# A change to a kernel

A Trainium2 kernel in raw Bass. Each change is traced through the code before it is run; then its result is given, and at the end why.

## The inputs

From the reference program:

~~~python
kernel_name = 'mk_gnn_preln_d2_gnn_r16_14cde9'
~~~

The reference program's inputs, by name, type and shape:

~~~text
x: float32 [3125, 256]
src: int32 [103125]
dst: int32 [103125]
edge_type_16: int32 [103125]
L0_gnn_W1: float32 [256, 256]
L0_gnn_b1: float32 [256]
L0_gnn_W2: float32 [256, 256]
L0_gnn_b2: float32 [256]
L0_gnn_W3: float32 [256, 256]
L0_gnn_b3: float32 [256]
L1_gnn_relvectors: float32 [16, 256]
L1_gnn_w_ih: float32 [768, 256]
L1_gnn_w_hh: float32 [768, 256]
L1_gnn_b_ih: float32 [768]
L1_gnn_b_hh: float32 [768]
~~~

## The kernel

This version passes the check below. Parts that the changes do not touch are left out, as marked.

~~~python
from contextlib import ExitStack
import concourse.bass as bass
from concourse import mybir
ALU = mybir.AluOpType
ACT = mybir.ActivationFunctionType
AX_X = mybir.AxisListType.X
F32, F16, I32 = mybir.dt.float32, mybir.dt.float16, mybir.dt.int32
RMAX = bass.bass_isa.ReduceOp.max
P = 128
EPS = 1e-5
BANK = 512
QUARTERS = 4
SUPER = QUARTERS * P
WINDOW = 20
# ... lines 15 to 17 left out
REL_ROW = 96
PACK, PACK_BITS = 5, 6
STEP_LEAST, STEP_MOST = 2, 5
OFFSET_LOADS, WORDS_AT = (11, 8, 7, 7, 8), (2, 4, 6, 8)
# ... lines 22 to 24 left out
GROUP = 4
REL_STAGES = 4
EARLY = 21
# ... lines 28 to 31 left out
LOADS = 4
BLOCK = 32
class Count:
    def __init__(self, sem, by=1):
        self.sem, self.by, self.n = sem, by, 0
    def up(self):
        self.n += self.by
        return self.sem, self.by
# ... lines 40 to 46 stand in the diff
    T = -(-N // P)
    TAIL = N - (T - 1) * P
    NS = -(-E // SUPER)
    Q = -(-NS // P)
    FULL = E // SUPER
# ... lines 52 to 55 left out
    CW = (N + WINDOW) // 2 * 2
    HALVES = D // P
    G = 3 * D
    CHUNK = BANK
    NC = -(-N // CHUNK)
# ... lines 61 to 66 left out
    SP, PE, DVE, ACTE, POOL = nc.sync, nc.tensor, nc.vector, nc.scalar, nc.gpsimd
    def rows(t):
        return P if t < T - 1 else TAIL
    with ExitStack() as ctx:
        def sb(name, shape, dt):
            return ctx.enter_context(nc.sbuf_tensor(name, shape, dt))
        def sem(name):
            return ctx.enter_context(nc.semaphore(name))
        count = sb("count", [P, T, CW], F16)
        node_a = sb("node_a", [P, T, 2, D], F16)
        node_b = sb("node_b", [P, T, 2, D], F16)
        params = sb("params", [P, (2 * HALVES + 3) * D], F32)
        weight = [params[:, i * HALVES * D:(i + 1) * HALVES * D].rearrange("p (f d) -> p f d", f=HALVES) for i in range(2)]
        bias = [params[:, (2 * HALVES + i) * D:(2 * HALVES + i + 1) * D] for i in range(3)]
# ... lines 81 to 87 stand in the diff
        stats = sb("stats", [P, 2, 6], F32)
        moments = sb("moments", [P, T, 2], F32)
        rstd = sb("rstd", [P, T], F32)
# ... lines 91 to 95 left out
        bounds = sb("bounds", [P, 8], F32)
        scales = sb("scales", [P, 8], F32)
# ... lines 98 to 100 left out
        ps = ctx.enter_context(nc.psum_tensor("ps", [P, 8, BANK], F32))
# ... lines 102 to 131 left out
        def aside(t, n, first=0):
# ... lines 133 to 146 left out
        w_early = [aside(i, 2 * HALVES * D).bitcast(F32).rearrange("p (f d) -> p f d", f=HALVES) for i in range(2)]
# ... lines 148 to 157 left out
        def piece(of, n, dt=F16):
# ... lines 159 to 187 left out
        NEAR, FAR = 3, 4
        PAIRED = T // 2
# ... lines 190 to 214 left out
        AHEAD = len(x1_tile)
        NH_BANK, H_BANK, RZ_BANK, NI_BANK = 2, 3, (4, 5), 6
# ... lines 217 to 225 left out
        w_in = [sem(f"w{i}_in") for i in range(3)]
# ... lines 227 to 231 left out
        dve_seq, act_seq = Count(sem("dve_seq")), Count(sem("act_seq"))
# ... lines 233 to 543 left out
        STATE_LOADS = P // BLOCK
# ... lines 545 to 688 left out
        (win_done, win_written, counts_done, hist_due, degrees_done, factors_ready,
# ... lines 690 to 696 stand in the diff
        x_turned, x_turned_out, x_weighted, tail_cleared = (sem(n) for n in ("x_turned", "x_turned_out", "x_weighted", "tail_cleared"))
        x_centred = [sem(f"x_centred{i}") for i in range(2)]
        ranks_counted, counts_out, columns_read = sem("ranks_counted"), sem("counts_out"), sem("columns_read")
# ... lines 700 to 706 stand in the diff
            "sums_done", "sums_out", "conv_done", "conv_read", "node_scaled", "node_high", "node_ready"))
        pair_mixed, pair_high, pair_ready, far_stored = (sem(n) for n in ("pair_mixed", "pair_high", "pair_ready", "far_stored"))
        far_in = [sem(f"far_in{c}") for c in range(FAR)]
# ... lines 710 to 715 stand in the diff
        x_again = [sem(f"x_again{k}") for k in range(XS)]
        x1_out = [sem(f"x1_out{k}") for k in range(XS)]
        chunks = [0, NC - 1, *range(1, NC - 1)]
        tiles_of = {c: list(range(c * CHUNK // P, min((c + 1) * CHUNK // P, T))) for c in range(NC)}
        order = [t for c in chunks for t in tiles_of[c]]
        place = {t: i for i, t in enumerate(order)}
        done_before = [sum(len(tiles_of[c]) for c in chunks[:i]) for i in range(NC + 1)]
# ... lines 723 to 729 left out
        LATER_TURNS = 8
# ... lines 731 to 773 left out
        def early_dram(first, end):
            size = P * 2 * D
            return flat_dram[first * size:end * size].rearrange("(t p d) -> p t d", p=P, d=2 * D)
# ... lines 777 to 831 left out
        def beside_pe(beat):
# ... lines 833 to 859 left out
            t = beat - WEIGH_AT
# ... lines 861 to 867 stand in the diff
                    PE.wait_ge(table_ready, t - 2)
                for f in range(HALVES):
                    last = PE.matmul(weighed(t)[0:m, :], turned_x(t)[:, f, 0:m], w_early[0][:, f, :], start=(f == 0), stop=(f == HALVES - 1))
# ... lines 871 to 900 left out
        def loops(op, first=0, end=T, engine=DVE):
# ... lines 902 to 1005 left out
        def scale_dve(step):
            TOP = 16.0
            one = 1 << 23
            if step == 0:
# ... lines 1010 to 1013 left out
                DVE.tensor_scalar(bounds[:, 2:3], fours[:, 4:5], TOP, 4.0, ALU.max, ALU.mult).then_inc(*dve_seq.up())
            elif step == 1:
                DVE.wait_ge(*dve_seq.now)
                DVE.scalar_tensor_tensor(out=bounds[:, 1:2], in0=fours[:, 1:2], scalar=bounds[:, 0:1], in1=fours[:, 3:4],
# ... lines 1018 to 1024 stand in the diff
                                  ALU.bitwise_and).then_inc(*dve_seq.up())
            elif step == 4:
# ... lines 1027 to 1088 left out
        def beside_act(beat):
            if beat == 6:
                ACTE.wait_ge(small_in, 48)
# ... lines 1092 to 1098 stand in the diff
                m = rows(t)
                ACTE.wait_ge(x_summed, min(t // 6, XG) + 1)
                ACTE.activation(h1[0:m, t, :], h1[0:m, t, :], ACT.Identity, bias=moments[0:m, t, 0:1], scale=2.0).then_inc(x_centred[0], 1)
# ... lines 1102 to 1114 left out
            if 0 <= t < T:
# ... lines 1116 to 1119 left out
                if t == T - 1:
                    ACTE.activation(node_a[:, t, :, :].rearrange("p a d -> p (a d)").rearrange("p (k c) -> p k c", c=P),
                                    ident16[:, :].unsqueeze(1).to_broadcast([P, 2 * HALVES, P]), ACT.Copy, scale=0.0).then_inc(tail_cleared, 1)
# ... lines 1123 to 1130 stand in the diff
            SP.dma_start(xt[1][:, :], spread(convs[0][1])).then_inc(bias1_in, 16)
            def store(u):
                SP.wait_ge(node_ready, u + 1)
                SP.dma_start(early_dram(u, u + 1)[:, 0, :], staged[u % 2].rearrange("p a d -> p (a d)")).then_inc(early_stored[u % 2], 16)
# ... lines 1135 to 1147 left out
            for g, (first, end) in enumerate(RELOADS):
                for u in range(stored, end):
                    store(u)
# ... lines 1151 to 1162 stand in the diff
            SP.wait_ge(conv_done, T)
            for c in range(CHAPTERS):
# ... lines 1165 to 1171 left out
                first = min(n, FULL - g0 * GROUP)
                SP.dma_start(chapter_starts[:, c % 2, 0:first], dst[g0 * GROUP * SUPER:(g0 * GROUP + first) * SUPER].rearrange("(p s e) -> p s e", p=1, e=SUPER)[:, :, 0],
# ... lines 1174 to 1180 stand in the diff
            return h % AGG_RING, max(h - AGG_RING + 1, 0)
        LOW_ROWS = [(TAIL, slice(0, REL_ROW - TAIL)), (REL_ROW + R, slice(REL_ROW - TAIL, TAIL))]
        DOUBLED = REL_ROW + R + TAIL - (REL_ROW - TAIL)
# ... lines 1184 to 1187 left out
        def sums_pe(h, nodes, c, f, tail_rows, sources, first, last, ready_at, between):
            cols = min(CHUNK, N - c * CHUNK)
            b, read = sums_bank(h)
            if first and read:
                PE.wait_ge(sums_out, read)
            for n, t in enumerate(sources):
                k = P if t < T - 1 else tail_rows
                if ready_at is not None:
                    PE.wait_ge(*ready_at(t))
                parts = range(1 if k == DOUBLED else 2)
                if k == DOUBLED and ready_at is not None:
                    PE.wait_ge(tail_doubled, 32)
                    PE.wait_ge(low_moved, 32)
                    PE.wait_ge(rel_rows_free, 1)
                for part in parts:
                    done = PE.matmul(ps[:, b, 0:cols], nodes[0:k, t, part, f * P:(f + 1) * P],
                                     count[0:k, t, c * CHUNK:c * CHUNK + cols],
                                     start=(first and n == 0 and part == 0), stop=(last and t == sources[-1] and part == parts[-1]))
                if last and t == sources[-1]:
                    done.then_inc(sums_done, 1)
                between(n)
        def with_tail(h, tail_rows, sources):
            return [T - 1, *sources] if h % 2 and tail_rows != REL_ROW + R else [*sources, T - 1]
        LATE = tiles_of[chunks[-1]]
        SOON = [t for t in order if t != T - 1 and t not in LATE]
        def first_sums_pe(h0, nodes, tail_rows, ready_at, between):
            for f in range(HALVES):
                sums_pe(h0 + f, nodes, chunks[0], f, tail_rows, SOON, True, False, ready_at, nothing if f else between)
            for f in range(HALVES):
                sums_pe(h0 + f, nodes, chunks[0], f, tail_rows, with_tail(h0 + f, tail_rows, LATE), False, True, ready_at, nothing)
        def conv_pe(j, i, t, at_col, sums):
# ... lines 1219 to 1229 stand in the diff
            PE.wait_ge(win_written, NS)
            PE.wait_ge(chunk_looped, 1)
            for u in range(EARLY, T):
                m = rows(u)
                PE.wait_ge(conv_read, u - OUT_SLOTS + 1)
                for t in range(T):
# ... lines 1236 to 1259 stand in the diff
                paired_sums_pe(p, paired_sums_next_pe)
            for n in range(gru_before(2), T):
                gru_pe(n)
        def convs_pe(layer, h0, i):
            c = chunks[i]
# ... lines 1265 to 1271 stand in the diff
                      tuple(block_sums_b)]
# ... lines 1273 to 1275 left out
        def columns_of(p, half):
            return slice(p * FREED + half * CHUNK, p * FREED + (half + 1) * CHUNK)
        def block(p, half, odd):
            return count[:, odd:T - 1:2, columns_of(p, half)]
        T1, B11, B21, B22, T2, T3, T4 = range(NEAR + FAR)
        OF_BLOCK = {T1: (1, 0), B11: (0, 0), B21: (0, 1), B22: (0, 1), T2: (1, 0), T3: (1, 0), T4: (1, 1)}
# ... lines 1282 to 1295 stand in the diff
            if which in (T2, T3):
# ... lines 1297 to 1331 left out
        def last_tail_pe(p):
            PE.wait_ge(*block_out_at(p, "t3"))
            tail_pe(p, T3, 1, 1).then_inc(last_done, 1)
        def paired_sums_first_pe(p):
# ... lines 1336 to 1342 stand in the diff
            product_pe(p, B11, early, True, next_of_first)
            product_pe(p, T1, early, True, nothing)
            product_pe(p, B21, early, True, nothing)
            PE.wait_ge(far_in[T4 - NEAR], 16)
# ... lines 1347 to 1370 left out
        def paired_sums_next_pe(p):
# ... lines 1372 to 1388 left out
            PE.wait_ge(*block_out_at(p, "t1"))
            PE.wait_ge(*step_at(p, "s4"))
            product_pe(p, B22, every, False, nothing)
# ... lines 1392 to 1398 stand in the diff
            gru_pe(n + 5)
            PE.wait_ge(*block_out_at(p, "t2"))
            PE.wait_ge(*step_at(p, "s3"))
            product_pe(p, T3, every, False, nothing).then_inc(product_done, 1)
# ... lines 1403 to 1430 left out
        def block_dve(p, which):
            blocks_of = block_sums[p % 2]
            to, of, plus, after = {"t1": (BLOCK_22, T1, first_sum, T1), "c11": (BLOCK_11, B21, first_sum, B21),
                                   "t2": (BLOCK_12, T2, first_sum, T2), "c12": (BLOCK_12, B22, blocks_of[BLOCK_12], B22),
# ... lines 1435 to 1441 stand in the diff
                                     op0=ALU.mult, op1=ALU.add).then_inc(block_out, 1)
        def node_factor_dve(i):
            DVE.tensor_scalar(dscale[:, :], dinv[:, :], scales[:, i:i + 1], None, ALU.mult).then_inc(*dve_seq.up())
            DVE.wait_ge(*dve_seq.now)
        def relu_tiles_dve(layer, tiles, first, nodes_next):
            for n, t in enumerate([*tiles, None]):
                if n:
                    before, j = tiles[n - 1], first + n - 1
                    mb, kb = rows(before), before % 2
                if t is not None:
                    m, k = rows(t), t % 2
                    DVE.wait_ge(conv_done, first + n + 1)
                    if first + n >= 2:
                        DVE.wait_ge(node_scaled, first + n - 1)
                    DVE.scalar_tensor_tensor(out=work[k][0:m, :], in0=ps[0:m, 4 + (first + n) % 4, 0:D], scalar=dinv[0:m, t:t + 1],
                                             in1=bias[layer][0:m, :], op0=ALU.mult, op1=ALU.add).then_inc(conv_read, 1)
                if n:
                    DVE.wait_ge(node_high, j + 1)
                    DVE.tensor_tensor(nodes_next[0:mb, before, 1, :], scaled[kb][0:mb, :], nodes_next[0:mb, before, 0, :],
                                      ALU.subtract).then_inc(node_ready, 1)
                if t is not None:
                    DVE.wait_ge(conv_read, first + n + 1)
                    if first + n >= 2:
                        DVE.wait_ge(node_ready, first + n - 1)
                    DVE.tensor_scalar(scaled[k][0:m, :], work[k][0:m, :], 0.0, dscale[0:m, t:t + 1],
                                      ALU.max, ALU.mult).then_inc(node_scaled, 1)
        def layers_dve():
# ... lines 1469 to 1475 left out
# ... lines 1476 to 1489 stand in the diff
                norm_dve(i, c)
            last = tiles_of[chunks[-1]]
# ... lines 1492 to 1507 left out
            for p in range(1, 3):
# ... lines 1509 to 1524 left out
                block_dve(p, "c22")
                gru_tile_dve(gru_order, gru_before(p) - 1)
# ... lines 1527 to 1533 stand in the diff
                first_sums_dve(c // 2)
# ... lines 1535 to 1545 left out
        def pair_mix_dve(i):
# ... lines 1547 to 1550 left out
            DVE.tensor_tensor(pair[:, 4, :], pair[:, 3, :], pair[:, 0, :], ALU.subtract).then_inc(*dve_seq.up())
            DVE.wait_ge(*dve_seq.now)
# ... lines 1553 to 1561 stand in the diff
        def norm_dve(nth, c):
            tiles = tiles_of[c]
            cols = slice(tiles[0], tiles[-1] + 1)
            for t in tiles:
                n = place[t]
                m, k, j, slot = rows(t), t % 2, 2 * T + n, n % XS
# ... lines 1568 to 1603 left out
        def node_high_act(j, t, nodes_next):
            m, k = rows(t), t % 2
            ACTE.wait_ge(node_scaled, j + 1)
            ACTE.activation(nodes_next[0:m, t, 0, :], scaled[k][0:m, :], ACT.Copy).then_inc(node_high, 1)
        def sums_act(h, to, cols, inverse_scale):
            ACTE.wait_ge(sums_done, h + 1)
            ACTE.activation(to[:, 0:cols], ps[:, sums_bank(h)[0], 0:cols], ACT.Copy, scale=inverse_scale).then_inc(sums_out, 1)
# ... lines 1611 to 1630 stand in the diff
                sums_act(h0 + HALVES * i, agg[:, 0, :], cols, scales[:, 4:5])
# ... lines 1632 to 1657 left out
        def norm_act(c, between):
# ... lines 1659 to 1672 left out
            for i in of:
                if i >= 2:
                    ACTE.wait_ge(pair_ready, 2 * (i - 1))
                    ACTE.wait_ge(state_turned, place[2 * i - 3] + 1 if i > PAIRS_BEFORE_TAIL + 1 else place[T - 1] + 1)
                    ACTE.wait_ge(node_ready, 2 * T + 1)
                for t in (2 * i, 2 * i + 1):
                    ACTE.activation(shaped_tile(t), x_tile[place[t] % XS][:, :].rearrange("p (f d) -> p f d", f=HALVES), ACT.Relu, bias=newt[:, 1, t:t + 1],
# ... lines 1680 to 1700 stand in the diff
                t, slot = order[n], n % XS
                if n >= XS:
                    SP.wait_ge(x1_shaped, n - XS + 1)
                    SP.wait_ge(x1_out[slot], 16 * (n // XS))
                SP.dma_start(x_tile[slot][0:rows(t), :], x[t * P:t * P + rows(t), :]).then_inc(x_again[slot], 16)
            for n in range(XS):
# ... lines 1707 to 1713 stand in the diff
                                     mixed_dram.rearrange("i p (c a d) -> p c i a d", c=FAR, a=2)[:, which - NEAR, :, :, :]).then_inc(far_in[which - NEAR], 16)
                for t in tiles_of[c]:
# ... lines 1716 to 1792 left out
        sums = early(HALVES * N).rearrange("p (f n) -> p f n", f=HALVES)
# ... lines 1794 to 1858 left out
        def each_edge_block(f, layer=None, table=None, relations=False):
            def block(k, nth, ids):
                block_sp(k, ids, table, relations)
                block_dve(k)
                block_pool(k, layer, table, relations)
                block_pe(k, nth, f, layer, table, relations)
# ... lines 1865 to 2015 left out
def kernel(**inputs):
# ... lines 2017 to 2030 left out
    out = nc.dram_tensor("out_0", shape, mb.dt.float32, kind="ExternalOutput").ap()
# ... lines 2032 to 2040 stand in the diff
~~~

## The check

Each version is built for the chip and then run in the instruction-level simulator with its race detector on. The run must end, and the outputs must be finite and agree with the reference within bounds. A version can fail by a data race, a semaphore race, a deadlock, NaN or inf, wrong values, a read of memory that it has not written, or a refusal by the build. The simulator fills memory that was never written with NaN and refuses most reads of bytes that still belong to an earlier tile.

## Change 1, to the kernel above

~~~diff
--- before.py
+++ after.py
@@ -40,7 +40,7 @@
     @property
     def now(self):
         return self.sem, self.n
-def program(nc, x, src, dst, rel, convs, relvec, w_ih_t, w_hh_t, b_ih, b_hh, x1_dram, table_dram, mixed_dram, h_dram, out):
+def program(nc, x, src, dst, rel, convs, relvec, w_ih_t, w_hh_t, b_ih, b_hh, x1_dram, table_dram, mixed_dram, second_dram, h_dram, out):
     N, D = x.shape
     E = src.shape[0]
     R = relvec.shape[0]
@@ -81,7 +81,8 @@
         agg = sb("agg", [P, HALVES, CHUNK], F32)
         pair_a = sb("pair_a", [P, 8, P], F32)
         work, scaled = ([pair_a[:, 4 * i + 2 * k:4 * i + 2 * k + 2, :].rearrange("p a d -> p (a d)") for k in range(2)] for i in range(2))
-        xt = [sb(f"xt{i}", [P, D], F32) for i in range(2)]
+        xt_both = sb("xt", [P, 2, D], F32)
+        xt = [xt_both[:, i, :] for i in range(2)]
         ident = sb("ident", [P, P], F32)
         ident16 = sb("ident16", [P, P], F16)
         ones16 = sb("ones16", [P, 1], F16)
@@ -690,7 +691,7 @@
          table_high, table_ready, tile_looped, chunk_looped) = (sem(n) for n in (
              "win_done", "win_written", "counts_done", "hist_due", "degrees_done",
              "factors_ready", "table_high", "table_ready", "tile_looped", "chunk_looped"))
-        w_early_in, bias1_in, small_in = [sem(f"w_early_in{i}") for i in range(2)], sem("bias1_in"), sem("small_in")
+        w_nodes_in, bias1_in, small_in = [sem(f"w_nodes_in{i}") for i in range(2)], sem("bias1_in"), sem("small_in")
         rel_counted, rel_out, rel_placed = (sem(n) for n in ("rel_counted", "rel_out", "rel_placed"))
         rel_stored = [sem(f"rel_stored{k}") for k in range(REL_STAGES)]
         chapter_in = [sem(f"chapter_in{k}") for k in range(2)]
@@ -700,7 +701,7 @@
         tail_zeroed, tail_doubled, low_moved, rel_rows_free = (sem(n) for n in ("tail_zeroed", "tail_doubled", "low_moved", "rel_rows_free"))
         early_stored = [sem(f"early_stored{k}") for k in range(2)]
         RELOADS = [(first, min(first + 6, EARLY)) for first in range(0, EARLY, 6)]
-        early_in = [sem(f"early_in{g}") for g in range(len(RELOADS))]
+        nodes_in = [sem(f"nodes_in{g}") for g in range(len(RELOADS))]
         abs_made, abs_summed, small_maxed, small_reduced, scales_ready = (sem(n) for n in (
             "abs_made", "abs_summed", "small_maxed", "small_reduced", "scales_ready"))
         sums_done, sums_out, conv_done, conv_read, node_scaled, node_high, node_ready = (sem(n) for n in (
@@ -710,6 +711,7 @@
         first_summed, product_done, last_done, rest_done, rest_out, first_out, block_out, step_made = (sem(n) for n in (
             "first_summed", "product_done", "last_done", "rest_done", "rest_out", "first_out", "block_out", "step_made"))
         rel_cleared, rel_again, rel_high, rel_table = (sem(n) for n in ("rel_cleared", "rel_again", "rel_high", "rel_table"))
+        parts_low = sem("parts_low")
         x1_added, norm_ready, x1_shaped = sem("x1_added"), sem("norm_ready"), sem("x1_shaped")
         x_tile = [xt[0][:, :], xt[1][:, :], weight[1][:, 0, :], weight[1][:, 1, :]]
         XS = len(x_tile)
@@ -861,7 +863,7 @@
             if 0 <= t < T:
                 m = rows(t)
                 if t == 0:
-                    PE.wait_ge(w_early_in[0], 16)
+                    PE.wait_ge(w_nodes_in[0], 16)
                     PE.wait_ge(x_turned_out, T)
                     PE.wait_ge(root_due.sem, 2)
                 elif t >= 3:
@@ -1018,7 +1020,8 @@
                                          op0=ALU.mult, op1=ALU.add).then_inc(*dve_seq.up())
             elif step == 2:
                 DVE.wait_ge(*dve_seq.now)
-                DVE.tensor_scalar(bounds[:, 0:2], bounds[:, 0:2], 1.0, None, ALU.max).then_inc(*dve_seq.up())
+                DVE.tensor_scalar(bounds[:, 0:1], bounds[:, 0:1], 1.0, 4.0, ALU.max, ALU.mult).then_inc(*dve_seq.up())
+                DVE.tensor_scalar(bounds[:, 1:2], bounds[:, 1:2], 1.0, None, ALU.max).then_inc(*dve_seq.up())
             elif step == 3:
                 DVE.wait_ge(*dve_seq.now)
                 DVE.tensor_scalar(bounds[:, 4:7].bitcast(I32), bounds[:, 0:3].bitcast(I32), 0x7F800000, None,
@@ -1092,7 +1095,7 @@
                 ACTE.activation(small_abs, small_early, ACT.Abs).then_inc(abs_made, 1)
             if beat in (4, 5):
                 i = beat - 4
-                ACTE.wait_ge(w_early_in[i], 16)
+                ACTE.wait_ge(w_nodes_in[i], 16)
                 ACTE.activation(agg[:, i, :].rearrange("p (f d) -> p f d", f=HALVES), w_early[i], ACT.Abs).then_inc(abs_made, 1)
             t = beat - CENTRE_AT
             if 0 <= t < T and t % 2 == 0:
@@ -1123,8 +1126,8 @@
                     ACTE.wait_ge(tail_cleared, 1)
                 ACTE.activation(node_a[0:m, t, 0, :], weighed(t)[0:m, :], ACT.Copy, scale=newt[0:m, 0, t:t + 1]).then_inc(table_high, 1)
         def build_sp():
-            SP.dma_start(w_early[0], convs[0][0].rearrange("(f p) d -> p f d", p=P)).then_inc(w_early_in[0], 16)
-            SP.dma_start(w_early[1], convs[1][0].rearrange("(f p) d -> p f d", p=P)).then_inc(w_early_in[1], 16)
+            SP.dma_start(w_early[0], convs[0][0].rearrange("(f p) d -> p f d", p=P)).then_inc(w_nodes_in[0], 16)
+            SP.dma_start(w_early[1], convs[1][0].rearrange("(f p) d -> p f d", p=P)).then_inc(w_nodes_in[1], 16)
             for i in range(2):
                 SP.dma_start(bias_early[:, i, :], convs[i][1].rearrange("(p f) -> p f", p=P)).then_inc(small_in, 16)
             SP.dma_start(rel_early, relvec.rearrange("r d -> (r d)").rearrange("(p d) -> p d", p=P)).then_inc(small_in, 16)
@@ -1151,12 +1154,10 @@
                 stored = max(stored, end)
                 for k in range(2):
                     SP.wait_ge(early_stored[k], 16 * len(range(k, end, 2)))
-                SP.dma_start(node_b[:, first:end, :, :].rearrange("p t a d -> p t (a d)"), early_dram(first, end)).then_inc(early_in[g], 16)
-            for i in (1, 0):
-                SP.dma_start(weight[i], convs[i or 2][0].rearrange("(f p) d -> p f d", p=P)).then_inc(w_in[i or 2], 16)
+                SP.dma_start(node_b[:, first:end, :, :].rearrange("p t a d -> p t (a d)"), early_dram(first, end)).then_inc(nodes_in[g], 16)
+            SP.dma_start(weight[1], convs[1][0].rearrange("(f p) d -> p f d", p=P)).then_inc(w_in[1], 16)
             for i in (1, 2):
                 SP.dma_start(bias[i], spread(convs[i][1])).then_inc(biases_in, 16)
-            SP.dma_start(xt[0][REL_ROW:REL_ROW + R, :], relvec).then_inc(rel_again, 16)
             def rel_rows_of(b, g0, g1):
                 first = b // 2 * 2 * WINDOW + b % 2
                 return rel_dram[g0:g1, first:first + 2 * R - 1:2, b * WINDOW:(b + 1) * WINDOW].rearrange("g r k -> r g k")
@@ -1174,7 +1175,7 @@
                              allow_slow_non_contiguous=True).then_inc(chapter_in[c % 2], 16)
                 if first < n:
                     SP.dma_start(chapter_starts[:, c % 2, first:n], dst[FULL * SUPER:FULL * SUPER + 1].rearrange("(p e) -> p e", p=1)).then_inc(chapter_in[c % 2], 16)
-        H_LAYER = HALVES * NC
+        H_THIRD = HALVES * 3
         PAIRS_BEFORE_TAIL = 2
         CONVS_AT = 3
         def sums_bank(h):
@@ -1219,11 +1220,11 @@
             m, b = rows(t), 4 + j % 4
             PE.wait_ge(conv_read, j - 3)
             for f in range(HALVES):
-                done = PE.matmul(ps[0:m, b, 0:D], sums[:, f, at_col:at_col + m], weight[i % 2][:, f, :], start=(f == 0),
+                done = PE.matmul(ps[0:m, b, 0:D], sums[f][:, at_col:at_col + m], weight[i % 2][:, f, :], start=(f == 0),
                                  stop=(f == HALVES - 1))
             done.then_inc(conv_done, 1)
         def first_ready(t):
-            return (early_in[t // 6], 16) if t < EARLY else (node_ready, t + 1)
+            return (nodes_in[t // 6], 16) if t < EARLY else (node_ready, t + 1)
         def nothing(n):
             pass
         def layers_pe():
@@ -1236,24 +1237,30 @@
                     last = PE.matmul(out_slot(u)[0:m, :], count[:, t, u * P:u * P + m], node_a[:, t, :, :].rearrange("p a d -> p (a d)"),
                                      start=(t == 0), stop=(t == T - 1))
                 last.then_inc(conv_done, 1)
-            def last_convs(layer):
-                def between(n):
-                    if n == CONVS_AT:
-                        convs_pe(layer, (layer - 1) * H_LAYER, NC - 1)
-                return between
-            for layer, nodes in ((1, node_b), (2, node_a)):
-                h0 = (layer - 1) * H_LAYER
-                tail_rows = REL_ROW if layer == 1 else DOUBLED
-                for i, c in enumerate(chunks):
-                    if layer == 2 and i == 0:
-                        first_sums_pe(h0, nodes, DOUBLED, lambda t: (node_ready, T + place[t] + 1), last_convs(1))
-                        continue
-                    for f in range(HALVES):
-                        h, ready_at = h0 + HALVES * i + f, None if i or f else first_ready
-                        sources = range(T - 1) if ready_at is None else [t for t in order if t != T - 1]
-                        sums_pe(h, nodes, c, f, tail_rows, with_tail(h, tail_rows, sources), True, True, ready_at, nothing)
-                        if f == 0 and i:
-                            convs_pe(layer, h0, i - 1)
+            def last_convs(n):
+                if n == CONVS_AT:
+                    half_convs_pe(PAIRS_OUT[-1], 1)
+            for i, c in enumerate(PLAIN):
+                for f in range(HALVES):
+                    h, ready_at = HALVES * i + f, None if i or f else first_ready
+                    sources = range(T - 1) if ready_at is None else [t for t in order if t != T - 1]
+                    sums_pe(h, node_b, c, f, REL_ROW, with_tail(h, REL_ROW, sources), True, True, ready_at, nothing)
+                    if f == 0 and i:
+                        convs_pe(1, 0, i - 1)
+            for p in PAIRS_OUT:
+                second_sums_pe(p)
+            for i, c in enumerate(chunks):
+                if i == 0:
+                    PE.wait_ge(*second_taken_at(PAIRS_OUT[-1], "c21"))
+                    first_sums_pe(H_THIRD, node_a, DOUBLED, lambda t: (node_ready, T + place[t] + 1), last_convs)
+                    continue
+                if c // 2 in PAIRS_OUT:
+                    PE.wait_ge(*second_step_at("a21" if c % 2 else "a12", c // 2))
+                for f in range(HALVES):
+                    h = H_THIRD + HALVES * i + f
+                    sums_pe(h, node_a, c, f, DOUBLED, with_tail(h, DOUBLED, range(T - 1)), True, True, None, nothing)
+                    if f == 0:
+                        convs_pe(2, H_THIRD, i - 1)
             PE.wait_ge(rel_placed, NS)
             paired_sums_pe(0, paired_sums_first_pe)
             for p in range(1, 3):
@@ -1265,7 +1272,7 @@
             PE.wait_ge(sums_out, h0 + HALVES * (i + 1))
             PE.wait_ge(w_in[layer], 16)
             for t in tiles_of[c]:
-                conv_pe(layer * T + place[t], layer, t, t * P - c * CHUNK, agg)
+                conv_pe(layer * T + place[t], layer, t, t * P - c * CHUNK, [agg[:, f, :] for f in range(HALVES)])
         gru_order = [*range(0, 8), T - 1, *range(8, T - 1)]
         first_sum, rest_sum = far_stage.rearrange("p c a d -> p (c a d)").bitcast(F32), pair_b[:, 0:2, :]
         block_sums = [(agg[:, 0, :], agg[:, 1, :], *(weight[f].rearrange("p f d -> p (f d)") for f in range(2))),
@@ -1282,14 +1289,190 @@
         PRODUCTS = [(T1, B11, B21, T4, T2, B22, T3), (B11, T1, B21, T2, B22, T4, T3)]
         BLOCKS_OUT = ("t1", "c11", "t2", "c12", "t3", "c21", "c22")
         STEPS = ("s2", "s4", "s3")
+        PLAIN, PAIRS_OUT = chunks[:3], (1, 2)
+        SECOND_PRODUCTS = (T1, B21, B11, T4, T2, B22, T3)
+        TAKEN, ADDED = ("t1", "c11", "c21"), ("c11", "c12", "tail", "b22", "c21", "c22")
+        SECOND_STEPS = [("s1", 1), ("s1", 2), ("s2", 1), ("s4", 1), ("s3", 1), ("s2", 2), ("s4", 2), ("y", 1), ("a12", 1), ("a21", 1),
+                        ("s3", 2), ("y", 2), ("a12", 2), ("a21", 2)]
+        second_11, second_12 = agg[:, 0, :], agg[:, 1, :]
+        second_21, second_22 = xt_both[:, :, :].rearrange("p a d -> p (a d)"), weight[0].rearrange("p f d -> p (f d)")
+        SLOT_P, SLOT_Q = 18, 12
+        PARTS, PART_PAIRS = 4, PAIRED // 4
+        PART_TILES = 2 * PART_PAIRS
+        PARTS_AT, HIGHS_AT = 10, (4, 16)
+        def tiles_a(first):
+            return node_a[:, first:first + PART_TILES, :, :].rearrange("p t a d -> p (t a d)")
+        def slot(first):
+            return tiles_a(first).rearrange("p (i a d) -> p i a d", a=2, d=P)
+        def second_place(p, which):
+            if p == 1:
+                return slot(SLOT_P if which in (T1, T2) else SLOT_Q)
+            if which in (T1, T2):
+                return slot(SLOT_P)
+            f = 1 if which == T4 else 0
+            return node_b[:, 0:T - 1:2, :, f * P:(f + 1) * P]
+        def second_table(p, which, i, part):
+            if which in (B11, B21, B22):
+                odd, f = int(which != B11), int(which == B22)
+                return node_b[:, 2 * i + odd, part, f * P:(f + 1) * P]
+            return second_place(p, which)[:, i, part, :]
+        SECOND_IN = {(1, T1): (nodes_in[0], 32), (1, T2): (nodes_in[0], 48), (2, T1): (nodes_in[0], 64), (2, T2): (nodes_in[0], 80),
+                     (1, T4): (nodes_in[1], 32), (1, T3): (nodes_in[1], 48), (2, T4): (nodes_in[2], 48), (2, T3): (nodes_in[3], 48)}
+        PART_ORDER = (T1, T3, T4, T2)
+        part_sums = tiles_a(PARTS_AT).bitcast(F32).rearrange("p (c n) -> p c n", c=4)
+        part_f16 = [tiles_a(first).rearrange("p (c i a d) -> p c i a d", c=4, a=2, d=P) for first in HIGHS_AT]
+        def second_product_at(p, which):
+            return product_done, 7 * (p - 1) + SECOND_PRODUCTS.index(which) + 1
+        def second_taken_at(p, which):
+            return first_out, 3 * (p - 1) + TAKEN.index(which) + 1
+        def second_added_at(p, which):
+            return block_out, 6 * (p - 1) + ADDED.index(which) + 1
+        def second_step_at(which, p):
+            return step_made, SECOND_STEPS.index((which, p)) + 1
+        SECOND_BANK = {T1: 0, T4: 0, B21: 1, B22: 1, B11: 2, T2: 2, T3: 2}
+        TAIL_SUMS = 3
+        def second_product_pe(p, which, start, tail_of):
+            half, odd = OF_BLOCK[which]
+            to = ps[:, SECOND_BANK[which], :]
+            for i in range(PAIRED):
+                for part in range(2):
+                    done = PE.matmul(to, second_table(p, which, i, part), count[:, 2 * i + odd, columns_of(p, half)],
+                                     start=(start and i == 0 and part == 0), stop=False, skip_group_check=True)
+            return second_tail_pe(p, to, *tail_of, False) if tail_of else done
+        def second_tail_pe(p, to, f, half, start):
+            for part in range(2):
+                done = PE.matmul(to, node_b[0:REL_ROW, T - 1, part, f * P:(f + 1) * P], count[0:REL_ROW, T - 1, columns_of(p, half)],
+                                 start=(start and part == 0), stop=(part == 1), skip_group_check=True)
+            return done
+        def second_sums_pe(p):
+            PE.wait_ge(*SECOND_IN[p, T1])
+            PE.wait_ge(*second_step_at("s1", p))
+            if p == 1:
+                PE.wait_ge(sums_out, 4)
+            else:
+                PE.wait_ge(*second_taken_at(p - 1, "c21"))
+            second_product_pe(p, T1, True, None).then_inc(product_done, 1)
+            if p == 1:
+                convs_pe(1, 0, 2)
+            else:
+                half_convs_pe(p - 1, 1)
+                PE.wait_ge(*second_added_at(p - 1, "b22"))
+            second_product_pe(p, B21, True, (0, 0)).then_inc(product_done, 1)
+            if p > 1:
+                PE.wait_ge(*second_added_at(p - 1, "c22"))
+            second_product_pe(p, B11, True, None).then_inc(product_done, 1)
+            second_tail_pe(p, ps[:, TAIL_SUMS, :], 1, 1, True)
+            PE.wait_ge(*SECOND_IN[p, T4])
+            PE.wait_ge(*second_taken_at(p, "t1"))
+            second_product_pe(p, T4, True, (0, 1)).then_inc(product_done, 1)
+            PE.wait_ge(*SECOND_IN[p, T2])
+            PE.wait_ge(*second_step_at("s2", p))
+            PE.wait_ge(*second_added_at(p, "c11"))
+            second_product_pe(p, T2, False, None).then_inc(product_done, 1)
+            PE.wait_ge(*second_taken_at(p, "c11"))
+            PE.wait_ge(*second_step_at("s4", p))
+            second_product_pe(p, B22, True, (1, 0)).then_inc(product_done, 1)
+            PE.wait_ge(*SECOND_IN[p, T3])
+            PE.wait_ge(*second_step_at("s3", p))
+            PE.wait_ge(*second_added_at(p, "c12"))
+            second_product_pe(p, T3, False, None).then_inc(product_done, 1)
+            half_convs_pe(p, 0)
+        def half_convs_pe(p, half):
+            c = 2 * p + half
+            PE.wait_ge(*second_added_at(p, "c22" if half else "b22"))
+            PE.wait_ge(w_in[1], 16)
+            for t in tiles_of[c]:
+                conv_pe(T + place[t], 1, t, t * P - c * CHUNK, [second_21, second_22] if half else [second_11, second_12])
+        def parts_dve(b):
+            tiles = slice(b * PART_TILES, (b + 1) * PART_TILES)
+            if b:
+                DVE.wait_ge(parts_low, b)
+            for g, (first, end) in enumerate(RELOADS):
+                if first < tiles.stop and end > tiles.start:
+                    DVE.wait_ge(nodes_in[g], 16)
+            if tiles.stop > EARLY:
+                DVE.wait_ge(node_ready, T)
+            for odd in range(2):
+                of = node_b[:, tiles.start + odd:tiles.stop:2, :, :].rearrange("p i a (f d) -> p i a f d", f=HALVES)
+                to = part_sums[:, 2 * odd:2 * odd + 2, :].rearrange("p f (i d) -> p i f d", i=PART_PAIRS)
+                DVE.tensor_tensor(to, of[:, :, 0, :, :], of[:, :, 1, :, :], ALU.add).then_inc(*dve_seq.up())
+            b11, b12, b21, b22 = (part_sums[:, c, :] for c in range(4))
+            DVE.wait_ge(*dve_seq.now)
+            DVE.tensor_tensor(b11, b12, b11, ALU.subtract).then_inc(*dve_seq.up())
+            DVE.tensor_tensor(b12, b12, b22, ALU.subtract).then_inc(*dve_seq.up())
+            DVE.wait_ge(*dve_seq.now)
+            DVE.tensor_tensor(b22, b22, b11, ALU.subtract).then_inc(*dve_seq.up())
+            DVE.wait_ge(*dve_seq.now)
+            DVE.tensor_tensor(b21, b21, b22, ALU.subtract).then_inc(pair_mixed, 1)
+        def part_stored_at(b):
+            return early_stored[b % 2], 16 * (len(range(b % 2, EARLY, 2)) + b // 2 + 1)
+        def parts_rows(b, part):
+            return part_f16[b % 2][:, :, :, part, :].rearrange("p c i d -> p (c i) d")
+        def parts_low_dve(b):
+            DVE.wait_ge(pair_high, b + 1)
+            DVE.tensor_tensor(parts_rows(b, 1), part_sums.rearrange("p c (i d) -> p (c i) d", d=P), parts_rows(b, 0), ALU.subtract).then_inc(parts_low, 1)
+        def parts_high_act(b):
+            ACTE.wait_ge(pair_mixed, b + 1)
+            if b >= 2:
+                ACTE.wait_ge(*part_stored_at(b - 2))
+            ACTE.activation(parts_rows(b, 0), part_sums.rearrange("p c (i d) -> p (c i) d", d=P), ACT.Copy).then_inc(pair_high, 1)
+        def parts_store_act(b):
+            ACTE.wait_ge(parts_low, b + 1)
+            size = PART_PAIRS * 2 * P
+            ACTE.dma_start(second_dram[:, :, b * size:(b + 1) * size].rearrange("c p n -> p c n"),
+                           part_f16[b % 2].rearrange("p c i a d -> p c (i a d)")).then_inc(early_stored[b % 2], 16)
+        def second_load_act(p, which):
+            to = second_place(p, which)
+            of = second_dram[PART_ORDER.index(which), :, :].rearrange("p (i a d) -> p i a d", a=2, d=P)
+            if (p, which) in ((2, T4), (2, T3)):
+                for part in range(2):
+                    ACTE.dma_start(to[:, :, part, :], of[:, :, part, :]).then_inc(SECOND_IN[p, which][0], 16)
+            else:
+                ACTE.dma_start(to, of).then_inc(SECOND_IN[p, which][0], 16)
+        def second_take_act(p, which):
+            to, of = {"t1": (second_22, T1), "c11": (second_11, B21), "c21": (second_21, T4)}[which]
+            ACTE.wait_ge(*second_product_at(p, of))
+            if which == "c11":
+                ACTE.wait_ge(conv_done, T + done_before[chunks.index(2 * p - 1 if p == 1 else 2 * p - 2) + 1])
+            elif p == 1:
+                ACTE.wait_ge(conv_read, T)
+            else:
+                ACTE.wait_ge(conv_done, T + done_before[chunks.index(2 * p - 1) + 1])
+            ACTE.activation(to, ps[:, SECOND_BANK[of], :], ACT.Copy, scale=scales[:, 3:4]).then_inc(first_out, 1)
+        def second_step_dve(which, p):
+            a11, y, x, a22 = block(p, 0, 0), block(p, 0, 1), block(p, 1, 0), block(p, 1, 1)
+            to, of, op = {"s1": (x, a22, ALU.add), "s2": (x, a11, ALU.subtract), "s4": (y, x, ALU.subtract), "s3": (x, a22, ALU.subtract),
+                          "y": (y, x, ALU.add), "a12": (y, a22, ALU.add), "a21": (x, a11, ALU.add)}[which]
+            n = SECOND_STEPS.index((which, p))
+            if which == "s1":
+                DVE.wait_ge(conv_done, T)
+                DVE.wait_ge(tile_looped, EARLY)
+                DVE.wait_ge(*dve_seq.now)
+            else:
+                DVE.wait_ge(*second_product_at(p, {"s2": T1, "s4": B21, "s3": T2}.get(which, T3)))
+            if n:
+                DVE.wait_ge(step_made, n)
+            DVE.tensor_tensor(to, to, of, op).then_inc(step_made, 1)
+        def second_add_dve(p, which):
+            to, bank, plus, after = {"c11": (second_11, SECOND_BANK[B11], second_11, B11), "c12": (second_12, SECOND_BANK[T2], second_22, T2),
+                                     "tail": (second_22, TAIL_SUMS, second_22, T4), "b22": (second_12, SECOND_BANK[B22], second_12, B22),
+                                     "c21": (second_21, SECOND_BANK[T3], second_21, T3), "c22": (second_22, SECOND_BANK[T3], second_22, T3)}[which]
+            DVE.wait_ge(*second_product_at(p, after))
+            DVE.wait_ge(*second_taken_at(p, {"c11": "c11", "c21": "c21"}.get(which, "t1")))
+            if which == "c12":
+                DVE.wait_ge(conv_done, T + done_before[chunks.index(2 * p - 1 if p == 1 else 2 * p - 2) + 1])
+            if which in ("tail", "b22", "c22"):
+                DVE.wait_ge(*second_added_at(p, {"tail": "c12", "b22": "c12", "c22": "tail"}[which]))
+            DVE.scalar_tensor_tensor(out=to, in0=ps[:, bank, :], scalar=scales[:, 3:4], in1=plus,
+                                     op0=ALU.mult, op1=ALU.add).then_inc(block_out, 1)
         def product_at(p, which):
             if which == "last":
                 return last_done, p + 1
-            return product_done, 7 * p + PRODUCTS[p > 0].index(which) + 1
+            return product_done, 14 + 7 * p + PRODUCTS[p > 0].index(which) + 1
         def block_out_at(p, which):
-            return block_out, 7 * p + BLOCKS_OUT.index(which) + 1
+            return block_out, 12 + 7 * p + BLOCKS_OUT.index(which) + 1
         def step_at(p, which):
-            return step_made, 3 * p + STEPS.index(which) + 1
+            return step_made, 14 + 3 * p + STEPS.index(which) + 1
         def bank_of(p, which):
             if which in (T1, B22):
                 return 1
@@ -1336,7 +1519,7 @@
             early, late = range(EARLY_PAIRS), range(EARLY_PAIRS, PAIRED)
             def next_of_first(n):
                 if n == CONVS_AT:
-                    convs_pe(2, H_LAYER, NC - 1)
+                    convs_pe(2, H_THIRD, NC - 1)
                 if n + 1 < EARLY_PAIRS:
                     PE.wait_ge(pair_ready, 2 * (n + 2))
             PE.wait_ge(pair_ready, 2)
@@ -1392,7 +1575,7 @@
             tail_pe(p, B22, 1, 0).then_inc(product_done, 1)
             gru_pe(n + 2)
             gru_pe(n + 3)
-            PE.wait_ge(first_out, p + 1)
+            PE.wait_ge(first_out, 6 + p + 1)
             product_pe(p, T4, every, True, nothing)
             tail_pe(p, T4, 0, 1).then_inc(product_done, 1)
             gru_pe(n + 4)
@@ -1435,7 +1618,7 @@
                                    "t3": (BLOCK_21, T3, first_sum, T3), "c21": (BLOCK_21, T4, blocks_of[BLOCK_21], T4),
                                    "c22": (BLOCK_22, T3, blocks_of[BLOCK_22], "last")}[which]
             DVE.wait_ge(*product_at(p, after))
-            DVE.wait_ge(first_out, p + 1)
+            DVE.wait_ge(first_out, 6 + p + 1)
             if which in ("c12", "c21", "c22"):
                 DVE.wait_ge(*block_out_at(p, {"c12": "t2", "c21": "t3", "c22": "t1"}[which]))
             DVE.scalar_tensor_tensor(out=blocks_of[to], in0=ps[:, bank_of(p, of), :], scalar=scales[:, 5:6], in1=plus,
@@ -1476,14 +1659,45 @@
             DVE.wait_ge(node_scaled, T)
             node_factor_dve(1)
             DVE.wait_ge(biases_in, 32)
-            for i, c in enumerate(chunks):
-                relu_tiles_dve(1, tiles_of[c], T + done_before[i], node_a)
+            def relu_chunk(c):
+                relu_tiles_dve(1, tiles_of[c], T + done_before[chunks.index(c)], node_a)
+            for b in range(2):
+                parts_dve(b)
+                second_step_dve("s1", b + 1)
+                parts_low_dve(b)
+            parts_dve(2)
+            parts_low_dve(2)
+            relu_chunk(PLAIN[0])
+            parts_dve(3)
+            parts_low_dve(3)
+            relu_chunk(PLAIN[1])
+            for p in PAIRS_OUT:
+                second_step_dve("s2", p)
+                relu_chunk(PLAIN[2] if p == 1 else 2 * p - 1)
+                second_step_dve("s4", p)
+                if p == 2:
+                    second_step_dve("y", 1)
+                second_add_dve(p, "c11")
+                if p == 2:
+                    second_step_dve("a12", 1)
+                    second_step_dve("a21", 1)
+                second_add_dve(p, "c12")
+                second_step_dve("s3", p)
+                second_add_dve(p, "tail")
+                second_add_dve(p, "b22")
+                second_add_dve(p, "c21")
+                second_add_dve(p, "c22")
+                relu_chunk(2 * p)
+            relu_chunk(2 * PAIRS_OUT[-1] + 1)
             relation = slice(REL_ROW, REL_ROW + R)
             DVE.wait_ge(conv_done, 2 * T)
             DVE.memset(node_b[:, T - 1, :, :], 0.0).then_inc(rel_cleared, 1)
+            second_step_dve("y", 2)
             DVE.wait_ge(rel_high, 1)
             DVE.scalar_tensor_tensor(out=node_b[relation, T - 1, 1, :], in0=xt[0][relation, :], scalar=scales[relation, 2:3],
                                      in1=node_b[relation, T - 1, 0, :], op0=ALU.mult, op1=ALU.subtract).then_inc(rel_table, 1)
+            second_step_dve("a12", 2)
+            second_step_dve("a21", 2)
             for i, c in enumerate(chunks):
                 if i + 1 < NC:
                     loops_dve(i, c)
@@ -1527,7 +1741,7 @@
             for n in range(gru_before(2), T):
                 gru_tile_dve(gru_order, n)
         def loops_dve(i, c):
-            DVE.wait_ge(sums_done, H_LAYER + HALVES * (i + 1))
+            DVE.wait_ge(sums_done, H_THIRD + HALVES * (i + 1))
             loops(ALU.subtract, tiles_of[c][0], tiles_of[c][-1] + 1).then_inc(chunk_looped, 1)
             if c % 2:
                 DVE.wait_ge(chunk_looped, 2 + i)
@@ -1553,9 +1767,9 @@
             DVE.tensor_tensor(pair[:, 6, :], pair[:, 2, :], pair[:, 4, :], ALU.subtract).then_inc(pair_mixed, 1)
         def pair_low_dve(i):
             pair, to = pairs[i % 2], far_of(i)
-            DVE.wait_ge(pair_high, 2 * i + 1)
+            DVE.wait_ge(pair_high, PARTS + 2 * i + 1)
             DVE.tensor_tensor(near[:, :, i, 1, :], pair[:, 0:NEAR, :], near[:, :, i, 0, :], ALU.subtract).then_inc(pair_ready, 1)
-            DVE.wait_ge(pair_high, 2 * i + 2)
+            DVE.wait_ge(pair_high, PARTS + 2 * i + 2)
             DVE.tensor_tensor(to[:, :, 1, :], pair[:, NEAR:NEAR + FAR, :], to[:, :, 0, :], ALU.subtract).then_inc(pair_ready, 1)
         def far_of(i):
             return far_stage if i < EARLY_PAIRS else far[:, :, i, :, :]
@@ -1611,20 +1825,53 @@
         def layers_act():
             for u in range(EARLY, T):
                 out_shape_act(u)
-            for i, c in enumerate(chunks):
-                if i:
-                    for t in tiles_of[chunks[i - 1]]:
-                        node_high_act(T + place[t], t, node_a)
+            def highs(c):
+                for t in tiles_of[c]:
+                    node_high_act(T + place[t], t, node_a)
+            def sums_of(i, f):
+                if i and f == 0:
                     ACTE.wait_ge(conv_done, T + done_before[i])
-                for f in range(HALVES):
-                    sums_act(HALVES * i + f, agg[:, f, :], min(CHUNK, N - c * CHUNK), scales[:, 3:4])
-            for t in tiles_of[chunks[NC - 1]]:
-                node_high_act(T + place[t], t, node_a)
+                sums_act(HALVES * i + f, agg[:, f, :], min(CHUNK, N - chunks[i] * CHUNK), scales[:, 3:4])
+            parts_high_act(0)
+            parts_store_act(0)
+            sums_of(0, 0)
+            for b in (1, 2):
+                parts_high_act(b)
+                parts_store_act(b)
+            sums_of(0, 1)
+            highs(PLAIN[0])
+            for f in range(HALVES):
+                sums_of(1, f)
+            parts_high_act(3)
+            parts_store_act(3)
+            sums_of(2, 0)
+            highs(PLAIN[1])
+            for b in range(PARTS - 2, PARTS):
+                ACTE.wait_ge(*part_stored_at(b))
+            second_load_act(1, T1)
+            second_load_act(1, T4)
+            sums_of(2, 1)
+            second_load_act(2, T4)
+            for p in PAIRS_OUT:
+                second_take_act(p, "t1")
+                second_load_act(p, T2)
+                highs(PLAIN[2] if p == 1 else 2 * p - 1)
+                second_take_act(p, "c11")
+                if p == 2:
+                    ACTE.wait_ge(*second_product_at(p, B11))
+                    second_load_act(p, T3)
+                second_take_act(p, "c21")
+                if p == 1:
+                    second_load_act(p, T3)
+                    ACTE.wait_ge(*second_product_at(p, T2))
+                    second_load_act(p + 1, T1)
+                highs(2 * p)
+            highs(2 * PAIRS_OUT[-1] + 1)
             relation = slice(REL_ROW, REL_ROW + R)
             ACTE.wait_ge(rel_cleared, 1)
             ACTE.wait_ge(rel_again, 16)
             ACTE.activation(node_b[relation, T - 1, 0, :], xt[0][relation, :], ACT.Copy, scale=scales[relation, 2:3]).then_inc(rel_high, 1)
-            h0 = H_LAYER
+            h0 = H_THIRD
             for i, c in enumerate(chunks):
                 cols = min(CHUNK, N - c * CHUNK)
                 ACTE.wait_ge(conv_done, 2 * T + done_before[i])
@@ -1680,21 +1927,24 @@
                                     scale=newt[:, 0, t:t + 1]).then_inc(x1_shaped, 1)
             for i in of:
                 pair = pairs[i % 2]
-                ACTE.wait_ge(pair_mixed, i + 1)
+                ACTE.wait_ge(pair_mixed, PARTS + i + 1)
                 ACTE.activation(near[:, :, i, 0, :], pair[:, 0:NEAR, :], ACT.Copy).then_inc(pair_high, 1)
                 if i < EARLY_PAIRS:
                     ACTE.wait_ge(far_stored, 16 * i)
                 else:
-                    ACTE.wait_ge(sums_done, 2 * H_LAYER)
+                    ACTE.wait_ge(sums_done, H_THIRD + HALVES * NC)
                 ACTE.activation(far_of(i)[:, :, 0, :], pair[:, NEAR:NEAR + FAR, :], ACT.Copy).then_inc(pair_high, 1)
                 if between and i == of[0]:
                     between()
         def layers_sp():
             SP.wait_ge(conv_done, T)
-            SP.wait_ge(sums_done, H_LAYER)
+            SP.wait_ge(*second_product_at(PAIRS_OUT[-1], T3))
             to_low_rows(count[:, T - 1, 0:N], count[0:TAIL, T - 1, 0:N], tail_doubled)
             SP.wait_ge(node_ready, T + place[T - 1] + 1)
             to_low_rows(node_a[:, T - 1, 0, :], node_a[0:TAIL, T - 1, 1, :], low_moved)
+            SP.wait_ge(conv_done, 2 * T)
+            SP.dma_start(xt[0][REL_ROW:REL_ROW + R, :], relvec).then_inc(rel_again, 16)
+            SP.dma_start(weight[0], convs[2][0].rearrange("(f p) d -> p f d", p=P)).then_inc(w_in[2], 16)
             SP.wait_ge(rel_table, 1)
             SP.wait_ge(rel_placed, NS)
             def load_x(n):
@@ -1707,7 +1957,7 @@
                 load_x(n)
             for c in chunks:
                 if c == chunks[-1]:
-                    SP.wait_ge(sums_done, 2 * H_LAYER)
+                    SP.wait_ge(sums_done, H_THIRD + HALVES * NC)
                     SP.wait_ge(far_stored, 16 * EARLY_PAIRS)
                     for which in (T4, T2, B22, T3):
                         SP.dma_start(far[:, which - NEAR, 0:EARLY_PAIRS, :, :],
@@ -2032,9 +2282,10 @@
     x1 = nc.dram_tensor("x1_scratch", shape, mb.dt.float32, kind="Internal").ap()
     table = nc.dram_tensor("table_scratch", shape, mb.dt.float32, kind="Internal").ap()
     state = nc.dram_tensor("state_scratch", (-(-shape[0] // P) * P * shape[1],), mb.dt.float32, kind="Internal").ap()
+    second = nc.dram_tensor("second_scratch", (4, 128, 3072), mb.dt.float16, kind="Internal").ap()
     mixed = nc.dram_tensor("mixed_scratch", (10, 128, 1024), mb.dt.float16, kind="Internal").ap()
     convs = [(ap[f"L0_gnn_W{i}"], ap[f"L0_gnn_b{i}"]) for i in (1, 2, 3)]
     program(nc, ap["x"], ap["src"], ap["dst"], ap["edge_type_16"], convs, ap["L1_gnn_relvectors"], ap["L1_gnn_w_ih"],
-            ap["L1_gnn_w_hh"], ap["L1_gnn_b_ih"], ap["L1_gnn_b_hh"], x1, table, mixed, state, out)
+            ap["L1_gnn_w_hh"], ap["L1_gnn_b_ih"], ap["L1_gnn_b_hh"], x1, table, mixed, second, state, out)
     result = run_bass_kernel_spmd(nc, [arrays], core_ids=[0])
     return result.results[0]["out_0"]
~~~

### Trace

**Step 1. Hunks in order.**
- Signature: adds `second_dram`.
- `xt` becomes slices of `xt_both` [P,2,D], same bytes.
- `w_early_in` and `early_in` are renamed `w_nodes_in` and `nodes_in`; new semaphore `parts_low`.
- `scale_dve` step 2: bounds 0 gains ×4, as a second op.
- `build_sp`: the loads of `weight[0]` and of relvec are removed.
- `H_THIRD` = 6 replaces `H_LAYER`; `conv_pe` takes a list of sums.
- `layers_pe`: layer 1 runs `PLAIN` chunks, then `second_sums_pe(1)` and `(2)`.
- Second-layer block: part tables in node_a, DRAM `second`, banks 0 to 3, `product_done`, `first_out`, `block_out`, `step_made`.
- Offsets 14, 12, 6 and `PARTS`; reordered `layers_dve`, `layers_act`, `layers_sp`; new DRAM tensor (4,128,3072).

**Step 2. Sizes.** 3072 = 12·2·128, so PAIRED = 12. With three column pairs plus a tail chunk, T = 25, NC = 7, chunks = [0,6,1,2,3,4,5]. `PLAIN` = [0,6,1]; the pairs cover 2,3 and 4,5. `done_before` = [0,4,5,9,13,17,21,25]. Six node_a tiles hold 3072 fp16: `part_sums` is 4×384 fp32 (tiles 10-15), and `part_f16` is 4·3·2·128 (tiles 4-9 and 16-21). Slot P is 18-23, slot Q 12-17. `second_21` and `second_22` are 512 fp32 each. Shapes agree.

**Step 3. Is the algebra right?** c0..c3 hold B11, B12, B21, B22. The DVE makes B12−B11 (T1), B12−B22 (−T3), B22−T1 (T2), B21−T2 (−T4). `PART_ORDER` = (T1,T3,T4,T2) matches those rows. Count steps: x = A21+A22, then −A11, then y = A12−x, then x −= A22 gives A21−A11. The signs of x and −T3 cancel. c11 = B21 product + B11; c12 = T1 + (B11+T2) + B22; c21 = T4 + (B11+T2+T3); c22 = T1 + the same. Each output gets one tail: (0,0), (1,0), (0,1), (1,1). Restoring: y+x = A12−A22, `a12` gives A12, `a21` gives A21. Winograd's form holds.

**Step 4. Does fp16 overflow?** T4 stays within four times a node; `ALU.max, ALU.mult` with 4.0 covers it. Step 1 reads bounds 0 before this. Step 3 waits on the `now` after both ops. The high/low pair keeps precision.

**Step 5. Can `early_stored` meet an SP wait by a part store?** A part store needs `parts_low`, which follows `DVE.wait_ge(biases_in, 32)`. Those DMAs are issued on SP after every `SP.wait_ge(early_stored[k], ...)`. So all those waits have passed. Targets: k=0 has 11 stores, so b=0 gives 192 and b=2 gives 208; `parts_high_act(2)` waits for 192 first. No two part stores share a semaphore in flight.

**Step 6. part_sums hazards.** `parts_dve(b)` waits `parts_low` b; the low op waits `pair_high` b+1, after ACT's read. b11, b12, b22, b21 have `dve_seq` waits at each RAW. b=3 reads tiles 18-23 and waits `nodes_in[3]` 16 and `node_ready` T.

**Step 7. Table loads.** The waits `part_stored_at(2)` and `(3)` cover all stores, hence DRAM and the staging bytes.
- (1,T1) to P and (1,T4) to Q: free.
- (1,T2) to P: after take "t1", i.e. product T1.
- (1,T3) to Q: after take "c21", i.e. product T4.
- (2,T1) to P: after product T2 of p=1; (2,T2) after T1 of p=2.
- (2,T4) to even node_b tiles, f=1: after `sums_of(2,1)`, `sums_done` 6. B11, B21 and B22 never read even f=1.
- (2,T3) to even f=0: after product B11 of p=2, its last reader.

Thresholds on `nodes_in[0]`, 32, 48, 64, 80, are each issued after the previous was consumed. `nodes_in[2]` and `[3]` reach 48 with two DMAs over the first 16.

**Step 8. Do relu writes hit live tables?** Chunk 1 (tiles 4-7) comes after the part stores. Chunk 2 (8-11) is outside the slots. Chunk 3 (12-15, slot Q) follows product T1 of p=2, issued after T3 of p=1. Chunks 4 and 5 (16-23) follow "c22" of p=2, hence T3. The low halves wait `node_high`.

**Step 9. PSUM banks.** `sums_bank` uses `AGG_RING`, whose value is not printed. T1 of p=1 waits `sums_out` 4, and h=6 waits "c21" taken, which frees bank 0. Both fit a ring of 3: bank 0 is last used by h=3, h=6 is bank 0, h=7 bank 1 (freed by "b22" in `half_convs_pe(2,0)`), h=8 bank 2 (freed by "c22" in `last_convs`). With a ring of 4, h=4 and h=6 would need more. The unseen constant stays unguessed, an open risk. Within pairs: T4 waits "t1"; B22 waits "c11" taken; T2 waits "c11" added; T3 waits "c12"; B11 of p=2 waits "c22", which itself waits "tail", freeing bank 3.

**Step 10. Bank shift at the paired sums.** The last sums are h=18,19 instead of 26,27. `paired_sums_first_pe` waits only `pair_ready` before B11; T1 and B21 come after the convs, which wait `sums_out` 20. B11's bank is left out. Under a ring of 3 the old free banks were 1 and 3, and bank 1 belongs to T1; bank 3 would still be free. No printed fault.

**Step 11. Deadlock walk.** ACT: high0, store, h0, parts 1 and 2, h1, highs(0), h2, h3, part 3, h4. PE supplies h4 after `convs_pe(1,0,0)`, whose reads come from `relu_chunk(0)`, placed before `parts_dve(3)`. `sums_of(2,0)` needs `conv_done` T+5, issued after h4. At p=2, take "t1" wants all four convs of chunk 3; the fourth (j = T+16) needs `conv_read` T+13, which is chunk 2's last read. PE issues them after T1 of p=2. `SECOND_STEPS` matches the DVE's call order through all 14.

**Step 12. Reuse of agg, xt, weight[0].** Take "c11" waits T+9 (p=1) or T+13 (p=2), the convs reading agg. `second_21` and `second_22` wait `conv_read` T, then T+17. The relvec and `weight[0]` loads now follow `conv_done` 2T, when the last conv has read both. `rel_again` and `w_in[2]` are still reached; SP waits on `rel_table` only afterwards. Tail rows of count are doubled after T3 of p=2, later than every tail matmul.

**Step 13. Offsets.** `first_out` 3·2 = 6, `block_out` 6·2 = 12, `product_done` 7·2 = 14, `step_made` 14, `pair_mixed` and `pair_high` 4, final `sums_done` 6+14 = 20. Each agrees.

**Step 14. Legality.** DVE ops take at most one PSUM input, with SBUF output; DMAs touch SBUF and DRAM only; partitions stay in dim 0.

**Step 15. Forecast.** No printed line gives a fault. The riskiest access is T1 of p=1 starting bank 0; `PE.wait_ge(sums_out, 4)` closes it if the ring is 3, as h=6's wait also implies. The version is expected to pass.

Verdict before the run: it passes the check (chance of passing: 77 in 100).

### Result

The version passed the check. It also gave the right result on a Trainium2 chip.

## Why change 1 passed

A near version failed with a semaphore race:

~~~text
SemaphoreRace: Activation (I-17228) waits for semaphore $244 parts_stored >= 16, which can be met by Activation (I-17219) (incremented it to 16) and also by Activation (I-17225) (incremented it to 32): on hardware the wait may pass after either.
~~~

From that version to this one:

~~~diff
--- before.py
+++ after.py
@@ -712,5 +712,5 @@
             "first_summed", "product_done", "last_done", "rest_done", "rest_out", "first_out", "block_out", "step_made"))
         rel_cleared, rel_again, rel_high, rel_table = (sem(n) for n in ("rel_cleared", "rel_again", "rel_high", "rel_table"))
-        parts_low, parts_stored = sem("parts_low"), sem("parts_stored")
+        parts_low = sem("parts_low")
         x1_added, norm_ready, x1_shaped = sem("x1_added"), sem("norm_ready"), sem("x1_shaped")
         x_tile = [xt[0][:, :], xt[1][:, :], weight[1][:, 0, :], weight[1][:, 1, :]]
@@ -1405,4 +1405,6 @@
             DVE.wait_ge(*dve_seq.now)
             DVE.tensor_tensor(b21, b21, b22, ALU.subtract).then_inc(pair_mixed, 1)
+        def part_stored_at(b):
+            return early_stored[b % 2], 16 * (len(range(b % 2, EARLY, 2)) + b // 2 + 1)
         def parts_rows(b, part):
             return part_f16[b % 2][:, :, :, part, :].rearrange("p c i d -> p (c i) d")
@@ -1413,5 +1415,5 @@
             ACTE.wait_ge(pair_mixed, b + 1)
             if b >= 2:
-                ACTE.wait_ge(parts_stored, 16 * (b - 1))
+                ACTE.wait_ge(*part_stored_at(b - 2))
             ACTE.activation(parts_rows(b, 0), part_sums.rearrange("p c (i d) -> p (c i) d", d=P), ACT.Copy).then_inc(pair_high, 1)
         def parts_store_act(b):
@@ -1419,5 +1421,5 @@
             size = PART_PAIRS * 2 * P
             ACTE.dma_start(second_dram[:, :, b * size:(b + 1) * size].rearrange("c p n -> p c n"),
-                           part_f16[b % 2].rearrange("p c i a d -> p c (i a d)")).then_inc(parts_stored, 16)
+                           part_f16[b % 2].rearrange("p c i a d -> p c (i a d)")).then_inc(early_stored[b % 2], 16)
         def second_load_act(p, which):
             to = second_place(p, which)
@@ -1845,5 +1847,6 @@
             sums_of(2, 0)
             highs(PLAIN[1])
-            ACTE.wait_ge(parts_stored, 16 * PARTS)
+            for b in range(PARTS - 2, PARTS):
+                ACTE.wait_ge(*part_stored_at(b))
             second_load_act(1, T1)
             second_load_act(1, T4)
~~~

The easiest place to break is reuse of the two staging buffers `part_f16[b % 2]`. `parts_high_act(2)` overwrites the one that part store 0 reads, while store 1 may also be in flight.

In the near version all four stores raised `parts_stored`. The wait for b = 2 was `16 * (b - 1)`, or 16. The message says 16 can be met by I-17219 (to 16) and by I-17225 (to 32). These are likely stores 0 and 1. Store 1 could satisfy the wait while store 0 is still reading its buffer.

`return early_stored[b % 2], 16 * (len(range(b % 2, EARLY, 2)) + b // 2 + 1)` separates them. Stores 0 and 2 bring semaphore 0 from 176 to 192 and 208; stores 1 and 3 bring semaphore 1 from 160 to 176 and 192. Store 2 is issued only after 192 was met, store 3 only after 176.

Borrowing these semaphores is safe. `DVE.wait_ge(biases_in, 32)` stands before any part, and the bias loads follow SP's last `early_stored` waits. The rule comes from the message, and from the Trainium skill's DMA page: one semaphore per slot in flight, since DMAs complete in no fixed order.

The trace in hindsight. The forecast was right. Step 5 decided it: it recounted 192 and 208, used `biases_in` to show that SP's waits were over, and found no two part stores in flight on one semaphore. That is exactly what the near version lacked.

Step 12 is false in "wait conv_read T, then T+17": for p = 2 the wait is `conv_done`, at T+17; only p = 1 waits on `conv_read`.

Steps 9 and 10 rest on the unprinted `AGG_RING` and on B11's unprinted bank; the pass settles that the simulator found no bank fault there. No step asked what orders `parts_dve(0)`, which writes node_a tiles 10 to 15, after the PE matmuls that read node_a; `DVE.wait_ge(node_scaled, T)` stands just before it, but the lines that raise `node_scaled` to T are left out.

To carry over. When a change adds DMAs that fill or drain alternating buffers, list for each wait every DMA then in flight on that semaphore, and check that only the intended one, or the intended ones together, can reach the value. Where a semaphore is borrowed, also check that, before the first new increment, each of its earlier waits has passed or the increments which that wait counts have landed.
